# A change to a kernel

A Trainium2 kernel in raw Bass. Each change is traced through the code before it is run; then its result is given, and at the end why.

## The inputs

The reference program's inputs, by name, type and shape:

~~~text
r_dense_t: float32 [512, 256]
ids: int32 [512, 26]
tbl_0: float32 [1000, 64]
tbl_1: float32 [125000, 64]
tbl_2: float32 [1000, 64]
tbl_3: float32 [12500, 64]
tbl_4: float32 [12500, 64]
tbl_5: float32 [12500, 64]
tbl_6: float32 [1000, 64]
tbl_7: float32 [12500, 64]
tbl_8: float32 [1000, 64]
tbl_9: float32 [1250, 64]
tbl_10: float32 [125000, 64]
tbl_11: float32 [1250, 64]
tbl_12: float32 [1250, 64]
tbl_13: float32 [1000, 64]
tbl_14: float32 [1000, 64]
tbl_15: float32 [1250, 64]
tbl_16: float32 [1000, 64]
tbl_17: float32 [1250, 64]
tbl_18: float32 [125000, 64]
tbl_19: float32 [1000, 64]
tbl_20: float32 [1250, 64]
tbl_21: float32 [1000, 64]
tbl_22: float32 [12500, 64]
tbl_23: float32 [1000, 64]
tbl_24: float32 [1000, 64]
tbl_25: float32 [1000, 64]
W_top1: float32 [768, 512]
b_top1: float32 [512]
W_top2: float32 [512, 256]
b_top2: float32 [256]
W_top3: float32 [256, 1]
L0_rec_Wd: float32 [128, 256]
L0_rec_gd: float32 [128]
L0_rec_bd: float32 [128]
L0_rec_Ws: float32 [128, 64]
L0_rec_gs: float32 [128]
L0_rec_bs: float32 [128]
L0_rec_Wsi: float32 [32, 26]
L0_rec_gsi: float32 [32]
L0_rec_bsi: float32 [32]
L0_rec_Wl: float32 [512, 528]
L0_rec_gl: float32 [512]
L0_rec_bl: float32 [512]
~~~

## The kernel

This version passes the check below.

~~~python
from contextlib import ExitStack
import numpy as np
import concourse.bass as bass
from concourse import mybir
ALU = mybir.AluOpType
ACT = mybir.ActivationFunctionType
AX = mybir.AxisListType
F32 = mybir.dt.float32
I32 = mybir.dt.int32
P = 128
VOCAB = [1000, 125000, 1000, 12500, 12500, 12500, 1000, 12500, 1000, 1250, 125000, 1250, 1250, 1000,
         1000, 1250, 1000, 1250, 125000, 1000, 1250, 1000, 12500, 1000, 1000, 1000]
NF = len(VOCAB)
D = 64
EW = 128
PR = 32
B = 512
CHUNKS = B // P
HALF = P // 2
TILES = HALF * NF // P
QUARTERS = 4
QB = HALF // QUARTERS
SLOTS = CHUNKS * QUARTERS
SPAN = 6
MAXD = 512
USED = 384
DENSE = 256
H1 = 512
H2 = 256
BANDS = 4
BAND = PR // BANDS
MOMENTS = PR + 2
KU = USED // P
KD = DENSE // P
EPS = 1e-5
def pair_pieces():
    pieces, at = [], 0
    for band in (0, 1, 3, 2):
        pair, end = BAND * BAND * band, PR * BAND
        while pair < end:
            number = min(end - pair, P - at % P)
            pieces.append((at // P, at % P, band, pair, number))
            at, pair = at + number, pair + number
    assert at % P == 0
    return pieces
PIECES = pair_pieces()
KZ = PIECES[-1][0] + 1
MOVES = 16 * (len(PIECES) + 1)
def first_sample(t):
    return P * t // NF
def tiles_of(q):
    end = [-(-(q1 + 1) * QB * NF // P) for q1 in range(QUARTERS)]
    begin = end[q - 1] if q else 0
    return begin, end[q] - begin
def mix_parts(q):
    parts = []
    for t in range(TILES):
        lo = max(q * QB, first_sample(t))
        hi = min((q + 1) * QB, (P * (t + 1) - 1) // NF + 1)
        if lo < hi:
            parts.append((t, lo - first_sample(t), lo - q * QB, hi - lo))
    return parts
PACK = {}
for _name, _width in (("eye", P), ("ws", EW), ("wsi", PR), ("gs", 1), ("gd", 1), ("bd", 1),
                      ("gl", USED // P), ("bl", USED // P), ("b1", H1 // P), ("b2", H2 // P), ("w3", H2 // P)):
    _at = max([end for _, end in PACK.values()], default=0)
    PACK[_name] = (_at, _at + _width)
PACKED = max(end for _, end in PACK.values())
PAIR_PACK = {}
for _name, _width in (("gsi_p", KZ), ("gsi_c", KZ), ("bsi_p", KZ), ("bsi_c", KZ), ("gsi_m", 1), ("is_p", KZ * MOMENTS),
                      ("is_c", KZ * MOMENTS)):
    _at = max([end for _, end in PAIR_PACK.values()], default=0)
    PAIR_PACK[_name] = (_at, _at + _width)
PAIR_COLUMNS = max(end for _, end in PAIR_PACK.values())
def tower(nc, table, ids, offs, small, row_w, owner, dense_t, wd_t, pairs, wl, w1, w2, z_dram, s_dram, out):
    with ExitStack() as ctx:
        def sb(name, shape, dt=F32):
            return ctx.enter_context(nc.sbuf_tensor(name, shape, dt))
        def psum(name, shape):
            return ctx.enter_context(nc.psum_tensor(name, shape, F32))
        def sem(name):
            return ctx.enter_context(nc.semaphore(name))
        turn_ps = psum("turn_ps", [P, 512])
        quad_ps = psum("quad_ps", [P, 512])
        mix_ps = psum("mix_ps", [P, 512])
        dots_ps = psum("dots_ps", [P, 512])
        proj_ps = psum("proj_ps", [P, 2, 512])
        o_ps = psum("o_ps", [P, 512])
        o_turn_ps = psum("o_turn_ps", [P, 512])
        dense_ps = [o_ps[:], o_turn_ps[:], dots_ps[:], mix_ps[:]]
        bl_ps = o_turn_ps
        xsum_ps = proj_ps[:, 1, :]
        moment_ps = o_ps[0:MOMENTS, :]
        o_last_ps = turn_ps
        h1_ps = [quad_ps[:], mix_ps[:], proj_ps[:, 0, :], proj_ps[:, 1, :]]
        h2_ps = [o_ps[:], dots_ps[:]]
        y_ps = turn_ps[:, 0:CHUNKS]
        ids_sb = sb("ids_sb", [P, CHUNKS * TILES * 2], I32)
        offs_sb = sb("offs_sb", [P, CHUNKS * TILES * 2], I32)
        rows_sb = sb("rows_sb", [P, CHUNKS * TILES * 2], I32)
        e_rows = sb("e_rows", [P, TILES, 2 * D])
        e_unit = sb("e_unit", [P, TILES, 2 * D])
        e_cols = sb("e_cols", [P, 2, 4 * P])
        e_prod = sb("e_prod", [P, 4 * 2, D])
        var_n = sb("var_n", [P, 8])
        std_n = sb("std_n", [P, 8])
        rstd_n = sb("rstd_n", [P, 8])
        f_sb = sb("f_sb", [P, 2, 2, 512])
        y_sq = sb("y_sq", [P, 2 * QB, PR])
        var_p = sb("var_p", [P, 2 * QB])
        std_p = sb("std_p", [P, 2 * QB])
        rstd_p = sb("rstd_p", [P, 2 * QB])
        feats = sb("feats", [P, 2, 2 * QB, PR + 2])
        z_mine = sb("z_mine", [P, CHUNKS, PR + 1, PR])
        moments = sb("moments", [MOMENTS, CHUNKS, 4, PR])
        z_pairs = sb("z_pairs", [P, KZ, 4, PR])
        moment_cols = sb("moment_cols", [MOMENTS, P])
        z_last = sb("z_last", [P, KZ, 4, PR])
        moment_last = sb("moment_last", [MOMENTS, P])
        small_sb = sb("small_sb", [P, PACKED])
        eye_sb, ws_sb, wsi_sb, gs_sb, gd_sb, bd_sb, gl_sb, bl_sb, b1_sb, b2_sb, w3_sb = (
            small_sb[:, begin:end] for begin, end in PACK.values())
        pairs_sb = sb("pairs_sb", [P, PAIR_COLUMNS])
        gsi_p, gsi_c, bsi_p, bsi_c, gsi_m, is_p, is_c = (pairs_sb[:, begin:end] for begin, end in PAIR_PACK.values())
        wl_gain = sb("wl_gain", [P, KZ])
        wl_bias = sb("wl_bias", [P, KZ])
        pick_p = sb("pick_p", [P, KZ, MOMENTS])
        pick_c = sb("pick_c", [P, KZ, MOMENTS])
        pick = sb("pick", [P, KZ, MOMENTS])
        one_w = sb("one_w", [P, KZ])
        moment_w = sb("moment_w", [MOMENTS, MAXD])
        moment_mean = sb("moment_mean", [MOMENTS, 1])
        ones = sb("ones", [P, P])
        eps = sb("eps", [P, 1])
        mixw_sb = sb("mixw_sb", [P, TILES, SPAN, PR])
        row_w_sb = sb("row_w_sb", [P, TILES, PR])
        row_w_mean = sb("row_w_mean", [P, TILES])
        owner_sb = sb("owner_sb", [P, TILES, SPAN])
        wsi_mean = sb("wsi_mean", [NF, 1])
        wsi_c = sb("wsi_c", [NF, PR])
        ws_mean = sb("ws_mean", [D, 1])
        ws_c = sb("ws_c", [D, EW])
        ws_rows = sb("ws_rows", [EW, 2, D])
        ws_grows = sb("ws_grows", [EW, D])
        gram = sb("gram", [P, P])
        proj_w = sb("proj_w", [P, EW])
        dense_sb = sb("dense_sb", [P, KD, B])
        wd_sb = sb("wd_sb", [P, KD, EW])
        wd_mean = sb("wd_mean", [P, KD])
        wd_c = sb("wd_c", [P, KD, EW])
        x_sq = sb("x_sq", [P, B])
        x_std = sb("x_std", [P, B])
        x_rstd = sb("x_rstd", [P, B])
        x_unit = sb("x_unit", [P, B])
        x_sb = sb("x_sb", [P, B])
        wl_sb = sb("wl_sb", [P, KZ, MAXD])
        wl_mean = sb("wl_mean", [P, KZ])
        w1_sb = sb("w1_sb", [P, KU + KD, H1])
        w1_g = sb("w1_g", [P, KU, H1])
        b1_all = sb("b1_all", [P, H1 // P])
        w2_sb = sb("w2_sb", [P, H1 // P, H2])
        o_sq = sb("o_sq", [P, MAXD])
        o_var = sb("o_var", [P, 1])
        o_std = sb("o_std", [P, 1])
        o_rstd = sb("o_rstd", [P, 1])
        o_unit = sb("o_unit", [P, USED])
        o_sb = sb("o_sb", [P, KU, B])
        h1_dense = sb("h1_dense", [P, H1 // P, B])
        h1_sb = sb("h1_sb", [P, H1 // P, B])
        h2_sb = sb("h2_sb", [P, H2 // P, B])
        y_out = sb("y_out", [P, CHUNKS])
        ids_in, small_in, mixw_in, dense_in = sem("ids_in"), sem("small_in"), sem("mixw_in"), sem("dense_in")
        w1_in, wl_in, w2_in, out_done = sem("w1_in"), sem("wl_in"), sem("w2_in"), sem("out_done")
        pairs_in, w1_dense_in = sem("pairs_in"), sem("w1_dense_in")
        gathered = [sem(f"gathered{q}") for q in range(QUARTERS)]
        rows_ready = sem("rows_ready")
        consts = sem("consts")
        prep_dve, prep_pe, prep_act = sem("prep_dve"), sem("prep_pe"), sem("prep_act")
        turned, cols_ready, quad_done, var_ready, std_ready, unit_ready = (
            sem(n) for n in ("turned", "cols_ready", "quad_done", "var_ready", "std_ready", "unit_ready"))
        mixed, f_ready, projected, sq_ready, ssq_ready, stdp_ready = (
            sem(n) for n in ("mixed", "f_ready", "projected", "sq_ready", "ssq_ready", "stdp_ready"))
        y_ready, x_placed, dotted, z_saved, z_moved, z_last_moved = (
            sem(n) for n in ("y_ready", "x_placed", "dotted", "z_saved", "z_moved", "z_last_moved"))
        chain = sem("chain")
        prod_done, rstdn_done, rstdp_done = (sem(n) for n in ("prod_done", "rstdn_done", "rstdp_done"))
        xsum_done, xsum_saved, pick_ready, moment_done, moment_saved, moment_ready = (
            sem(n) for n in ("xsum_done", "xsum_saved", "pick_ready", "moment_done", "moment_saved", "moment_ready"))
        o_done, osq_done, ovar_done, ostd_done, orstd_done, o_scaled, o_turned, o_saved, x_ready, moments_ready = (
            sem(n) for n in ("o_done", "osq_done", "ovar_done", "ostd_done", "orstd_done", "o_scaled", "o_turned",
                             "o_saved", "x_ready", "moments_ready"))
        wl_summed, z_out = sem("wl_summed"), sem("z_out")
        bl_done, b1_ready, dense_done, dense_saved, wl_mean_ready, wl_ready, w1_ready, h1_summed = (
            sem(n) for n in ("bl_done", "b1_ready", "dense_done", "dense_saved", "wl_mean_ready", "wl_ready",
                             "w1_ready", "h1_summed"))
        h1_done, h1_ready, h2_done, h2_ready, top_done, y_done = (
            sem(n) for n in ("h1_done", "h1_ready", "h2_done", "h2_ready", "top_done", "y_done"))
        block = ctx.enter_context(nc.Block())
        def slots(eng, stages, extra=()):
            latest = max(late for late, _ in stages)
            def slot(chunk, q, s=None):
                for late, stage in stages:
                    if s is None or 0 <= s - late < SLOTS:
                        stage(chunk + (q - late) // QUARTERS, (q - late) % QUARTERS)
                for after, work in extra:
                    if s == after:
                        work()
            peeled = -(-latest // QUARTERS) * QUARTERS
            for s in range(peeled):
                slot(s // QUARTERS, s % QUARTERS, s)
            with eng.Fori(peeled // QUARTERS, CHUNKS) as chunk:
                for q in range(QUARTERS):
                    slot(chunk, q)
            for s in range(SLOTS, SLOTS + latest):
                slot(s // QUARTERS, s % QUARTERS, s)
        def wait(eng, semaphore, count):
            if not isinstance(count, int) or count > 0:
                eng.wait_ge(semaphore, count)
        def with_last(stage):
            def of_chunk(chunk, q):
                if q == QUARTERS - 1:
                    stage(chunk)
            return of_chunk
        def is_last(chunk):
            return isinstance(chunk, int) and chunk == CHUNKS - 1
        def in_loop(stage):
            return with_last(lambda chunk: None if isinstance(chunk, int) else stage(chunk))
        @block.sync
        def _(sp):
            sp.dma_start(ids_sb[:], ids).then_inc(ids_in, 16)
            sp.dma_start(offs_sb[:], offs).then_inc(ids_in, 16)
            sp.dma_start(small_sb[:], small).then_inc(small_in, 16)
            sp.dma_start(wd_sb[:], wd_t).then_inc(dense_in, 16)
            sp.dma_start(dense_sb[:], dense_t).then_inc(dense_in, 16)
            sp.dma_start(w1_sb[:, KU:KU + KD, :], w1[:, KU:KU + KD, :]).then_inc(w1_dense_in, 16)
            sp.dma_start(row_w_sb[:], row_w).then_inc(mixw_in, 16)
            sp.dma_start(owner_sb[:], owner).then_inc(mixw_in, 16)
            sp.dma_start(pairs_sb[:], pairs).then_inc(pairs_in, 16)
            sp.wait_ge(gathered[0], 32 * tiles_of(0)[1])
            sp.dma_start(w1_sb[:, 0:KU, :], w1[:, 0:KU, :]).then_inc(w1_in, 16)
            for q in range(1, QUARTERS):
                sp.wait_ge(gathered[q], 32 * tiles_of(q)[1])
                begin, end = (q - 1) * KZ // 3, q * KZ // 3
                sp.dma_start(wl_sb[:, begin:end, :], wl[:, begin:end, :]).then_inc(wl_in, 16)
            sp.dma_start(w2_sb[:], w2).then_inc(w2_in, 16)
            def write_z(chunk):
                sp.wait_ge(z_saved, chunk * QUARTERS + QUARTERS)
                mine = z_mine[:, bass.ds(chunk, 1), :, :]
                sp.dma_start(z_dram[bass.ds(chunk, 1), :, :, :].rearrange("s b p n -> p (s b) n"),
                             mine[:, :, 1:PR + 1, :].rearrange("p s (b c) g -> p (s b) (c g)", b=BANDS)).then_inc(z_out, 16)
                sp.dma_start(s_dram[bass.ds(chunk, 1), :, :].rearrange("s p g -> p (s g)"),
                             mine[:, :, 0, :].rearrange("p s g -> p (s g)")).then_inc(z_out, 16)
                sp.wait_ge(z_out, chunk * 32 + 32)
            def read_z(chunk, pairs_on_rows, semaphore):
                for t, row, band, pair, number in PIECES:
                    sp.dma_start(pairs_on_rows[row:row + number, t, :, :],
                                 z_dram[bass.ds(chunk, 1), band, :, :].rearrange(
                                     "s (k p) (c g) -> (s p c) k g", k=4, g=PR)[pair:pair + number, :, :]
                                 ).then_inc(semaphore, 16)
                sp.dma_start(moments[0:PR, bass.ds(chunk, 1), :, :].rearrange("p s k g -> p (s k) g"),
                             s_dram[bass.ds(chunk, 1), :, :].rearrange("s (k p) g -> p (s k) g", k=4)
                             ).then_inc(semaphore, 16)
            write_z(0)
            read_z(0, z_pairs, z_moved)
            with sp.Fori(1, CHUNKS - 1) as chunk:
                write_z(chunk)
                sp.wait_ge(o_done, chunk)
                sp.wait_ge(moments_ready, chunk)
                read_z(chunk, z_pairs, z_moved)
            write_z(CHUNKS - 1)
            read_z(CHUNKS - 1, z_last, z_last_moved)
            sp.wait_ge(y_done, 1)
            sp.dma_start(out, y_out[:]).then_inc(out_done, 16)
            sp.wait_ge(out_done, 16)
        @block.gpsimd
        def _(pool):
            pool.memset(ones[:], 1.0).then_inc(consts, 1)
            pool.memset(eps[:], EPS).then_inc(consts, 1)
            pool.memset(gram[:], 0.0).then_inc(consts, 1)
            pool.memset(proj_w[:], 0.0).then_inc(consts, 1)
            pool.memset(feats[:, :, :, 0], 1.0).then_inc(consts, 1)
            pool.wait_ge(rows_ready, 1)
            for chunk in range(CHUNKS):
                for q in range(QUARTERS):
                    wait(pool, unit_ready, QUARTERS * (chunk - 1) + q + 1)
                    t0, nt = tiles_of(q)
                    for t in range(t0, t0 + nt):
                        for ab in range(2):
                            col = (chunk * TILES + t) * 2 + ab
                            pool.indirect_dma_start(
                                out=e_rows[:, t, D * ab:D * (ab + 1)], out_offset=None, in_=table,
                                in_offset=bass.IndirectOffsetOnAxis(ap=rows_sb[:, col:col + 1], axis=0),
                            ).then_inc(gathered[q], 16)
        @block.tensor
        def _(pe):
            pe.wait_ge(small_in, 16)
            pe.wait_ge(consts, 5)
            pe.wait_ge(prep_dve, 2)
            pe.matmul(quad_ps[:, 0:PR], ones[0:NF, :], wsi_c[:], start=True, stop=True).then_inc(prep_pe, 1)
            pe.transpose(turn_ps[:, 0:D], ws_c[:], eye_sb[0:D, 0:D]).then_inc(prep_pe, 1)
            pe.wait_ge(prep_act, 2)
            pe.matmul(mix_ps[:, 0:D], ws_rows[:].rearrange("p a d -> p (a d)"), ws_rows[:, 0, :], start=True,
                      stop=True).then_inc(prep_pe, 1)
            pe.wait_ge(prep_act, 3)
            pe.transpose(dots_ps[0:D, 0:EW], ws_grows[:], eye_sb).then_inc(prep_pe, 1)
            pe.wait_ge(dense_in, 32)
            pe.wait_ge(prep_dve, 3)
            for j in range(KD):
                mm = pe.matmul(proj_ps[:, 0, :], wd_c[:, j, :], dense_sb[:, j, :], start=(j == 0), stop=(j == KD - 1))
            mm.then_inc(prep_pe, 1)
            def top_dense(j):
                for c in range(KD):
                    mm = pe.matmul(dense_ps[j], w1_sb[:, KU + c, P * j:P * (j + 1)], dense_sb[:, c, :],
                                   start=(c == 0), stop=(c == KD - 1))
                mm.then_inc(dense_done, 1)
            pe.wait_ge(w1_dense_in, 16)
            top_dense(0)
            pe.wait_ge(prep_act, 6)
            pe.matmul(proj_ps[:, 1, :], ones[:], x_sq[:], start=True, stop=True).then_inc(prep_pe, 1)
            for j in range(1, H1 // P):
                top_dense(j)
            def sum_x():
                pe.wait_ge(x_ready, 1)
                pe.matmul(xsum_ps, ones[:], x_sb[:], start=True, stop=True).then_inc(xsum_done, 1)
                pe.wait_ge(dense_saved, H1 // P)
            def top_bl():
                pe.wait_ge(w1_in, 16)
                for j in range(H1 // P):
                    for c in range(KU):
                        mm = pe.matmul(bl_ps[:, j:j + 1], w1_sb[:, c, P * j:P * (j + 1)], bl_sb[:, c:c + 1],
                                       start=(c == 0), stop=(c == KU - 1))
                mm.then_inc(bl_done, 1)
                pe.wait_ge(xsum_saved, 1)
            def weigh_moments(first, number):
                pe.wait_ge(wl_in, 16 * 3)
                pe.wait_ge(pick_ready, 1)
                for c in range(first, first + number):
                    mm = pe.matmul(moment_ps, pick[:, c, :], wl_sb[:, c, :], start=(c == 0), stop=(c == KZ - 1))
                if first + number == KZ:
                    mm.then_inc(moment_done, 1)
            def turn(chunk, q):
                t0, nt = tiles_of(q)
                s = chunk * QUARTERS + q
                pe.wait_ge(gathered[q], chunk * (32 * nt) + 32 * nt)
                wait(pe, cols_ready, s)
                for t in range(nt):
                    mm = pe.transpose(turn_ps[:, P * t:P * (t + 1)], e_rows[:, t0 + t, :], eye_sb)
                mm.then_inc(turned, 1)
            def mix(chunk, q):
                s = chunk * QUARTERS + q
                pe.wait_ge(unit_ready, s + 1)
                wait(pe, f_ready, 2 * s)
                for n, (t, lo, at, number) in enumerate(mix_parts(q)):
                    mm = pe.matmul(mix_ps[:, PR * at:PR * (at + number)], e_unit[:, t, :],
                                   mixw_sb[:, t, lo:lo + number, :].rearrange("k b p -> k (b p)"),
                                   start=(n == 0), stop=(n == len(mix_parts(q)) - 1), skip_group_check=True)
                mm.then_inc(mixed, 1)
            def quad(chunk, q):
                _, nt = tiles_of(q)
                s = chunk * QUARTERS + q
                pe.wait_ge(cols_ready, s + 1)
                wait(pe, var_ready, s)
                for t in range(nt):
                    mm = pe.matmul(quad_ps[:, P * t:P * (t + 1)], e_cols[:, q % 2, P * t:P * (t + 1)], gram[:],
                                   start=True, stop=True)
                mm.then_inc(quad_done, 1)
            def dots(chunk, q):
                s = chunk * QUARTERS + q
                pe.wait_ge(y_ready, 2 * s + 2)
                pe.wait_ge(x_placed, s + 1)
                wait(pe, z_saved, s)
                for g in range(2 * QB // 4):
                    for k in range(4):
                        f = feats[:, q % 2, 4 * g + k, :]
                        mm = pe.matmul(dots_ps[PR * k:PR * (k + 1), (PR + 1) * g:(PR + 1) * (g + 1)], f[:, 2:PR + 2],
                                       f[:, 0:PR + 1], start=True, stop=True)
                mm.then_inc(dotted, 1)
            def project(chunk, q):
                s = chunk * QUARTERS + q
                for ab in range(2):
                    wait(pe, y_ready, 2 * s - 1 + ab)
                    pe.wait_ge(f_ready, 2 * s + ab + 1)
                    pe.matmul(proj_ps[:, ab, :], proj_w[:], f_sb[:, q % 2, ab, :], start=True,
                              stop=True).then_inc(projected, 1)
            def linear(chunk, part=range(KZ + 1)):
                pe.wait_ge(wl_ready, KZ)
                pe.wait_ge(moment_ready, 1)
                if is_last(chunk):
                    pairs_on_rows, moments_on_rows, bank = z_last, moment_last, o_last_ps
                    pe.wait_ge(z_last_moved, MOVES)
                    pe.wait_ge(cols_ready, SLOTS)
                else:
                    pairs_on_rows, moments_on_rows, bank = z_pairs, moment_cols, o_ps
                    pe.wait_ge(z_moved, chunk * MOVES + MOVES)
                    wait(pe, o_scaled, chunk)
                for c in part:
                    if c < KZ:
                        pe.matmul(bank[:], pairs_on_rows[:, c, :, :].rearrange("p k g -> p (k g)"), wl_sb[:, c, :],
                                  start=(c == 0), stop=False)
                    else:
                        pe.wait_ge(moments_ready, chunk + 1)
                        pe.matmul(bank[:], moments_on_rows[:], moment_w[:], start=False, stop=True).then_inc(o_done, 1)
            def turn_o(chunk):
                pe.wait_ge(o_scaled, chunk + 1)
                wait(pe, o_saved, chunk)
                for j in range(KU):
                    mm = pe.transpose(o_turn_ps[:, P * j:P * (j + 1)], o_unit[:, P * j:P * (j + 1)], eye_sb)
                mm.then_inc(o_turned, 1)
            slots(pe, [(3, project), (1, quad), (0, turn), (2, mix), (4, dots), (8, in_loop(turn_o)), (7, in_loop(linear))],
                  extra=[(1, sum_x), (1, top_bl), (3, lambda: weigh_moments(0, 3)),
                         (4, lambda: weigh_moments(3, KZ - 3)), (SLOTS + 2, lambda: linear(CHUNKS - 2, range(0, 3)))])
            def top_1(j, first, number):
                for c in range(KU):
                    mm = pe.matmul(h1_ps[j][:, P * first:P * (first + number)], w1_g[:, c, P * j:P * (j + 1)],
                                   o_sb[:, c, P * first:P * (first + number)], start=(c == 0), stop=(c == KU - 1))
                return mm
            pe.wait_ge(w1_ready, 1)
            pe.wait_ge(w2_in, 16)
            pe.wait_ge(o_saved, CHUNKS - 2)
            linear(CHUNKS - 2, range(3, KZ + 1))
            for j in range(H1 // P):
                top_1(j, 0, CHUNKS - 2)
            turn_o(CHUNKS - 2)
            pe.wait_ge(o_saved, CHUNKS - 1)
            for j in range(H1 // P):
                top_1(j, CHUNKS - 2, 1).then_inc(h1_done, 1)
            linear(CHUNKS - 1)
            def top_2(first, number, turn):
                for c in range(H1 // P):
                    pe.wait_ge(h1_ready, H1 // P * turn + c + 1)
                    for j in range(H2 // P):
                        mm = pe.matmul(h2_ps[j][:, P * first:P * (first + number)], w2_sb[:, c, P * j:P * (j + 1)],
                                       h1_sb[:, c, P * first:P * (first + number)], start=(c == 0),
                                       stop=(c == H1 // P - 1), skip_group_check=True)
                        if c == H1 // P - 1:
                            mm.then_inc(h2_done, 1)
            def top_3(first, number, turn):
                pe.wait_ge(h2_ready, H2 // P * (turn + 1))
                for chunk in range(first, first + number):
                    for c in range(H2 // P):
                        mm = pe.matmul(y_ps[:, chunk:chunk + 1], h2_sb[:, c, P * chunk:P * (chunk + 1)], w3_sb[:, c:c + 1],
                                       start=(c == 0), stop=(c == H2 // P - 1))
                return mm
            pe.wait_ge(z_saved, SLOTS)
            top_2(0, CHUNKS - 1, 0)
            turn_o(CHUNKS - 1)
            pe.wait_ge(o_saved, CHUNKS)
            for j in range(H1 // P):
                top_1(j, CHUNKS - 1, 1).then_inc(h1_done, 1)
            top_3(0, CHUNKS - 1, 0)
            top_2(CHUNKS - 1, 1, 1)
            top_3(CHUNKS - 1, 1, 1).then_inc(top_done, 1)
        @block.scalar
        def _(act):
            act.wait_ge(consts, 5)
            act.activation(x_std[:, 0:1], eps[:, 0:1], ACT.Sqrt)
            act.wait_ge(small_in, 16)
            act.wait_ge(prep_pe, 1)
            for half in range(2):
                for ab in range(2):
                    last = act.copy(f_sb[D:P, half, ab, :].rearrange("p (b q) -> p b q", q=PR),
                                    quad_ps[D:P, 0:PR].unsqueeze(1).to_broadcast([P - D, QB, PR]))
            last.then_inc(prep_act, 1)
            act.wait_ge(prep_pe, 2)
            act.copy(ws_rows[:], turn_ps[:, 0:D].unsqueeze(1).to_broadcast([P, 2, D])).then_inc(prep_act, 1)
            act.activation(ws_grows[:], turn_ps[:, 0:D], ACT.Copy, scale=gs_sb[:, 0:1]).then_inc(prep_act, 1)
            act.wait_ge(prep_pe, 3)
            act.copy(gram[0:D, 0:D], mix_ps[0:D, 0:D])
            act.copy(gram[D:P, D:P], mix_ps[D:P, 0:D]).then_inc(prep_act, 1)
            act.wait_ge(prep_pe, 4)
            act.copy(proj_w[D:D + 1, :], ws_sb[D:D + 1, :])
            act.copy(proj_w[0:D, :], dots_ps[0:D, 0:EW]).then_inc(prep_act, 1)
            act.wait_ge(prep_pe, 5)
            act.activation(x_sq[:], proj_ps[:, 0, :], ACT.Square).then_inc(prep_act, 1)
            act.wait_ge(prep_pe, 6)
            act.activation(x_std[:], proj_ps[:, 1, :], ACT.Sqrt, bias=eps[:, 0:1], scale=1.0 / EW).then_inc(prep_act, 1)
            for j in range(H1 // P):
                act.wait_ge(dense_done, j + 1)
                act.copy(h1_dense[:, j, :], dense_ps[j]).then_inc(dense_saved, 1)
            def square(chunk, q):
                s = chunk * QUARTERS + q
                wait(act, ssq_ready, s)
                for ab in range(2):
                    act.wait_ge(projected, 2 * s + ab + 1)
                    act.activation(y_sq[:, QB * ab:QB * (ab + 1), :].rearrange("p b q -> p (b q)"),
                                   proj_ps[:, ab, :], ACT.Square).then_inc(sq_ready, 1)
            def save_cols(chunk, q):
                _, nt = tiles_of(q)
                s = chunk * QUARTERS + q
                act.wait_ge(turned, s + 1)
                wait(act, quad_done, s - 1)
                act.copy(e_cols[:, q % 2, 0:P * nt], turn_ps[:, 0:P * nt]).then_inc(cols_ready, 1)
            def save_f(chunk, q):
                s = chunk * QUARTERS + q
                act.wait_ge(mixed, s + 1)
                wait(act, projected, 2 * s - 2)
                for ab in range(2):
                    act.copy(f_sb[0:D, q % 2, ab, :], mix_ps[D * ab:D * (ab + 1), :]).then_inc(f_ready, 1)
            def root_n(chunk, q):
                s = chunk * QUARTERS + q
                act.wait_ge(var_ready, s + 1)
                act.activation(std_n[:], var_n[:], ACT.Sqrt, bias=eps[:, 0:1], scale=1.0 / EW).then_inc(std_ready, 1)
            def root_p(chunk, q):
                s = chunk * QUARTERS + q
                act.wait_ge(ssq_ready, s + 1)
                act.activation(std_p[:], var_p[:], ACT.Sqrt, bias=eps[:, 0:1], scale=1.0 / PR).then_inc(stdp_ready, 1)
            def place_x(chunk, q):
                s = chunk * QUARTERS + q
                act.wait_ge(x_ready, 1)
                wait(act, dotted, s - 1)
                x = x_sb[:].rearrange("p (s k q a i) -> p s k q a i", s=CHUNKS, k=4, q=QUARTERS, a=2)
                for ab in range(2):
                    src = x[:, bass.ds(chunk, 1), :, q, ab, :].rearrange("p s k i -> p (s i) k")
                    last = act.copy(feats[:, q % 2, QB * ab:QB * (ab + 1), 1].rearrange("p (i k) -> p i k", k=4), src)
                last.then_inc(x_placed, 1)
            def save_z(chunk, q):
                s = chunk * QUARTERS + q
                act.wait_ge(dotted, s + 1)
                n = 2 * QB // 4
                act.copy(z_mine[:, bass.ds(chunk, 1), :, n * q:n * (q + 1)].rearrange("p s c g -> p (s c) g"),
                         dots_ps[:, 0:(PR + 1) * n].rearrange("p (g c) -> p c g", c=PR + 1)).then_inc(z_saved, 1)
            def save_xsum():
                act.wait_ge(xsum_done, 1)
                act.copy(moments[PR:PR + 1, :, :, :].rearrange("p s k g -> p (s k g)"),
                         xsum_ps[PR:PR + 1, :]).then_inc(xsum_saved, 1)
            def save_moment_w():
                act.wait_ge(moment_done, 1)
                act.activation(moment_w[:], moment_ps, ACT.Copy, scale=gsi_m[0:MOMENTS, :]).then_inc(moment_saved, 1)
            def gain_wl(first, number):
                act.wait_ge(wl_mean_ready, 1)
                act.wait_ge(moment_done, 1)
                for c in range(first, first + number):
                    act.activation(wl_sb[:, c, :], wl_sb[:, c, :], ACT.Identity, bias=wl_bias[:, c:c + 1],
                                   scale=wl_gain[:, c:c + 1]).then_inc(wl_ready, 1)
            def gain_w1():
                act.wait_ge(w1_in, 16)
                for c in range(KU):
                    last = act.activation(w1_g[:, c, :], w1_sb[:, c, :], ACT.Copy, scale=gl_sb[:, c:c + 1])
                last.then_inc(w1_ready, 1)
            def take_moments(chunk):
                if is_last(chunk):
                    act.wait_ge(z_last_moved, MOVES)
                else:
                    act.wait_ge(z_moved, chunk * MOVES + MOVES)
                    wait(act, o_done, chunk)
                act.copy((moment_last if is_last(chunk) else moment_cols)[:],
                         moments[:, bass.ds(chunk, 1), :, :].rearrange("p s k g -> p (s k g)")
                         ).then_inc(moments_ready, 1)
            def square_o(chunk):
                act.wait_ge(o_done, chunk + 1)
                act.activation(o_sq[:], (o_last_ps if is_last(chunk) else o_ps)[:], ACT.Square).then_inc(osq_done, 1)
            def root_o(chunk):
                act.wait_ge(ovar_done, chunk + 1)
                act.activation(o_std[:], o_var[:], ACT.Sqrt, bias=eps[:, 0:1], scale=1.0 / MAXD).then_inc(ostd_done, 1)
            def scale_o(chunk):
                act.wait_ge(orstd_done, chunk + 1)
                act.activation(o_unit[:], (o_last_ps if is_last(chunk) else o_ps)[:, 0:USED], ACT.Copy, scale=o_rstd[:, 0:1]).then_inc(o_scaled, 1)
            def save_o(chunk):
                act.wait_ge(o_turned, chunk + 1)
                act.copy(o_sb[:, :, :].rearrange("p j (s b) -> p j s b", b=P)[:, :, bass.ds(chunk, 1), :],
                         o_turn_ps[:, 0:USED].rearrange("p (j s b) -> p j s b", s=1, b=P)).then_inc(o_saved, 1)
            slots(act, [(8, in_loop(square_o)), (2, root_n), (3, square), (3, root_p), (8, in_loop(root_o)),
                        (8, in_loop(scale_o)), (0, save_cols), (3, place_x), (2, save_f), (4, save_z), (8, in_loop(save_o)),
                        (6, with_last(lambda chunk: None if is_last(chunk) else take_moments(chunk)))],
                  extra=[(1, save_xsum), (2, gain_w1), (5, save_moment_w), (5, lambda: gain_wl(0, 1)),
                         (6, lambda: gain_wl(1, 2)), (7, lambda: gain_wl(3, KZ - 3))])
            def relu_1(first, number, turn):
                for j in range(H1 // P):
                    act.wait_ge(h1_summed, H1 // P * turn + j + 1)
                    at = slice(P * first, P * (first + number))
                    act.activation(h1_sb[:, j, at], h1_dense[:, j, at], ACT.Relu,
                                   bias=b1_all[:, j:j + 1]).then_inc(h1_ready, 1)
            def relu_2(first, number, turn):
                for j in range(H2 // P):
                    act.wait_ge(h2_done, H2 // P * turn + j + 1)
                    at = slice(P * first, P * (first + number))
                    act.activation(h2_sb[:, j, at], h2_ps[j][:, at], ACT.Relu, bias=b2_sb[:, j:j + 1]).then_inc(h2_ready, 1)
            square_o(CHUNKS - 2)
            root_o(CHUNKS - 2)
            scale_o(CHUNKS - 2)
            save_o(CHUNKS - 2)
            take_moments(CHUNKS - 1)
            relu_1(0, CHUNKS - 1, 0)
            square_o(CHUNKS - 1)
            root_o(CHUNKS - 1)
            scale_o(CHUNKS - 1)
            save_o(CHUNKS - 1)
            relu_2(0, CHUNKS - 1, 0)
            relu_1(CHUNKS - 1, 1, 1)
            relu_2(CHUNKS - 1, 1, 1)
            act.wait_ge(top_done, 1)
            act.copy(y_out[:], y_ps).then_inc(y_done, 1)
        @block.vector
        def _(dve):
            links = [0]
            def link(instruction):
                links[0] += 1
                instruction.then_inc(chain, 1)
                dve.wait_ge(chain, links[0])
            def centre(out, in_, mean, width):
                link(dve.tensor_reduce(mean, in_, AX.X, ALU.add))
                link(dve.tensor_scalar(mean, mean, 1.0 / width, None, ALU.mult))
                return dve.tensor_tensor(out, in_, mean.unsqueeze(2).to_broadcast(list(in_.shape)), ALU.subtract)
            dve.wait_ge(ids_in, 32)
            dve.tensor_tensor(rows_sb[:], ids_sb[:], offs_sb[:], ALU.add).then_inc(rows_ready, 1)
            dve.wait_ge(small_in, 16)
            centre(ws_c[:].unsqueeze(1), ws_sb[0:D, :].unsqueeze(1), ws_mean[:], EW).then_inc(prep_dve, 1)
            centre(wsi_c[:].unsqueeze(1), wsi_sb[0:NF, :].unsqueeze(1), wsi_mean[:], PR).then_inc(prep_dve, 1)
            dve.wait_ge(dense_in, 32)
            centre(wd_c[:], wd_sb[:], wd_mean[:], EW).then_inc(prep_dve, 1)
            dve.memset(var_n[:], 1.0)
            dve.memset(moments[PR:MOMENTS, :, :, :], 1.0)
            dve.wait_ge(mixw_in, 32)
            link(centre(row_w_sb[:], row_w_sb[:], row_w_mean[:], PR))
            wide = [P, TILES, SPAN, PR]
            dve.tensor_tensor(mixw_sb[:], row_w_sb[:].unsqueeze(2).to_broadcast(wide),
                              owner_sb[:].unsqueeze(3).to_broadcast(wide), ALU.mult).then_inc(prep_dve, 1)
            dve.wait_ge(prep_act, 7)
            link(dve.reciprocal(x_rstd[:], x_std[:]))
            link(dve.tensor_tensor(x_unit[:], proj_ps[:, 0, :], x_rstd[:], ALU.mult))
            dve.tensor_scalar(x_sb[:], x_unit[:], gd_sb[:, 0:1], bd_sb[:, 0:1], ALU.mult, ALU.add).then_inc(x_ready, 1)
            def variance_p(chunk, q):
                s = chunk * QUARTERS + q
                wait(dve, stdp_ready, s)
                for ab in range(2):
                    dve.wait_ge(sq_ready, 2 * s + ab + 1)
                    last = dve.tensor_reduce(var_p[:, QB * ab:QB * (ab + 1)], y_sq[:, QB * ab:QB * (ab + 1), :], AX.X,
                                             ALU.add)
                last.then_inc(ssq_ready, 1)
            def variance_n(chunk, q):
                t0, nt = tiles_of(q)
                s = chunk * QUARTERS + q
                dve.wait_ge(quad_done, s + 1)
                wait(dve, std_ready, s)
                dve.wait_ge(gathered[q], chunk * (32 * nt) + 32 * nt)
                dve.tensor_tensor(e_prod[:, 0:2 * nt, :].rearrange("p a d -> p (a d)"), quad_ps[:, 0:P * nt],
                                  e_rows[:, t0:t0 + nt, :].rearrange("p t d -> p (t d)"), ALU.mult).then_inc(prod_done, 1)
                dve.wait_ge(prod_done, s + 1)
                dve.tensor_reduce(var_n[:, 0:2 * nt], e_prod[:, 0:2 * nt, :], AX.X, ALU.add).then_inc(var_ready, 1)
            def norm_p(chunk, q):
                s = chunk * QUARTERS + q
                wide = [P, QB, PR]
                dve.wait_ge(stdp_ready, s + 1)
                dve.reciprocal(rstd_p[:], std_p[:]).then_inc(rstdp_done, 1)
                dve.wait_ge(rstdp_done, s + 1)
                wait(dve, dotted, s - 1)
                for ab in range(2):
                    dve.tensor_tensor(feats[:, q % 2, QB * ab:QB * (ab + 1), 2:PR + 2],
                                      proj_ps[:, ab, :].rearrange("p (b q) -> p b q", q=PR),
                                      rstd_p[:, QB * ab:QB * (ab + 1)].unsqueeze(2).to_broadcast(wide),
                                      ALU.mult).then_inc(y_ready, 1)
            def norm_n(chunk, q):
                t0, nt = tiles_of(q)
                s = chunk * QUARTERS + q
                dve.wait_ge(std_ready, s + 1)
                dve.reciprocal(rstd_n[:], std_n[:]).then_inc(rstdn_done, 1)
                dve.wait_ge(rstdn_done, s + 1)
                wait(dve, mixed, s - QUARTERS + 1 + (q < QUARTERS - 1))
                dve.tensor_tensor(e_unit[:, t0:t0 + nt, :].rearrange("p t (a d) -> p (t a) d", d=D),
                                  e_rows[:, t0:t0 + nt, :].rearrange("p t (a d) -> p (t a) d", d=D),
                                  rstd_n[:, 0:2 * nt].unsqueeze(2).to_broadcast([P, 2 * nt, D]),
                                  ALU.mult).then_inc(unit_ready, 1)
            def sum_b1():
                dve.wait_ge(bl_done, 1)
                dve.tensor_tensor(b1_all[:], bl_ps[:, 0:H1 // P], b1_sb, ALU.add).then_inc(b1_ready, 1)
            def mean_wl(first, number):
                dve.wait_ge(wl_in, 16 * 3)
                dve.tensor_reduce(wl_mean[:, first:first + number], wl_sb[:, first:first + number, :], AX.X,
                                  ALU.add).then_inc(wl_summed, 1)
                if first + number == KZ:
                    dve.wait_ge(wl_summed, 2)
                    link(dve.tensor_scalar(wl_mean[:], wl_mean[:], -1.0 / MAXD, None, ALU.mult))
                    dve.tensor_tensor(wl_bias[:], wl_mean[:], wl_gain[:], ALU.mult).then_inc(wl_mean_ready, 1)
            def choose_moments():
                dve.wait_ge(pairs_in, 16)
                shape = [P, KZ, MOMENTS]
                link(dve.tensor_tensor(pick_p[:], is_p.rearrange("p (k m) -> p k m", m=MOMENTS),
                                       bsi_c.unsqueeze(2).to_broadcast(shape), ALU.mult))
                link(dve.tensor_tensor(pick_c[:], is_c.rearrange("p (k m) -> p k m", m=MOMENTS),
                                       bsi_p.unsqueeze(2).to_broadcast(shape), ALU.mult))
                link(dve.tensor_tensor(pick[:], pick_p[:], pick_c[:], ALU.add))
                link(dve.tensor_tensor(one_w[:], bsi_p, bsi_c, ALU.mult))
                dve.tensor_scalar(pick[:, :, MOMENTS - 1], one_w[:], float(EW), None, ALU.mult).then_inc(pick_ready, 1)
                link(dve.tensor_tensor(wl_gain[:], gsi_p, gsi_c, ALU.mult))
            def centre_moment_w():
                dve.wait_ge(moment_saved, 1)
                link(dve.tensor_reduce(moment_mean[:], moment_w[:], AX.X, ALU.add))
                link(dve.tensor_scalar(moment_mean[:], moment_mean[:], 1.0 / MAXD, None, ALU.mult))
                dve.tensor_scalar(moment_w[:], moment_w[:], moment_mean[:, 0:1], None,
                                  ALU.subtract).then_inc(moment_ready, 1)
            def variance_o(chunk):
                dve.wait_ge(osq_done, chunk + 1)
                dve.tensor_reduce(o_var[:], o_sq[:], AX.X, ALU.add).then_inc(ovar_done, 1)
            def invert_o(chunk):
                dve.wait_ge(ostd_done, chunk + 1)
                dve.reciprocal(o_rstd[:], o_std[:]).then_inc(orstd_done, 1)
            slots(dve, [(2, norm_n), (8, in_loop(variance_o)), (3, variance_p), (8, in_loop(invert_o)), (3, norm_p),
                        (1, variance_n)],
                  extra=[(1, choose_moments), (1, sum_b1), (3, lambda: mean_wl(0, 3)), (4, lambda: mean_wl(3, KZ - 3)),
                         (5, centre_moment_w)])
            def add_dense(first, number, turn):
                for j in range(H1 // P):
                    dve.wait_ge(h1_done, H1 // P * turn + j + 1)
                    at = slice(P * first, P * (first + number))
                    dve.tensor_tensor(h1_dense[:, j, at], h1_ps[j][:, at], h1_dense[:, j, at],
                                      ALU.add).then_inc(h1_summed, 1)
            variance_o(CHUNKS - 2)
            invert_o(CHUNKS - 2)
            add_dense(0, CHUNKS - 1, 0)
            variance_o(CHUNKS - 1)
            invert_o(CHUNKS - 1)
            add_dense(CHUNKS - 1, 1, 1)
def kernel(**inputs):
    import concourse.bacc as bacc
    from concourse.bass_utils import run_bass_kernel_spmd
    a = {k: np.asarray(v) for k, v in inputs.items()}
    def by_partition(m):
        return np.ascontiguousarray(m.reshape(-1, P, m.shape[1]).transpose(1, 0, 2))
    def columns(v):
        return np.ascontiguousarray(v.reshape(-1, P).T)
    order = np.arange(B).reshape(CHUNKS, 2, QUARTERS, QB // 4, 4).transpose(0, 4, 2, 1, 3).reshape(-1)
    small = np.zeros((P, PACKED), np.float32)
    def put(name, v):
        begin, end = PACK[name]
        small[:v.shape[0], begin:end] = v
    put("eye", np.eye(P, dtype=np.float32))
    put("ws", np.concatenate([a["L0_rec_Ws"].T, a["L0_rec_bs"][None]]))
    put("wsi", a["L0_rec_Wsi"].T)
    put("gs", columns(a["L0_rec_gs"]))
    put("gd", columns(a["L0_rec_gd"]))
    put("bd", columns(a["L0_rec_bd"]))
    put("gl", columns(a["L0_rec_gl"][:USED]))
    put("bl", columns(a["L0_rec_bl"][:USED]))
    put("b1", columns(a["b_top1"]))
    put("b2", columns(a["b_top2"]))
    put("w3", columns(a["W_top3"][:, 0]))
    row = np.arange(TILES * P).reshape(TILES, P)
    sample, feature = row // NF, row % NF
    starts = np.concatenate([[0], np.cumsum(VOCAB)[:-1]]).astype(np.int32)
    offs = np.broadcast_to(starts[feature].T[:, None, :, None], (P, CHUNKS, TILES, 2)).reshape(P, -1)
    ids = a["ids"].reshape(CHUNKS, 2, TILES, P).transpose(3, 0, 2, 1).reshape(P, -1)
    row_w = a["L0_rec_Wsi"].T[feature].transpose(1, 0, 2)
    first = np.array([first_sample(t) for t in range(TILES)])[:, None]
    owner = ((sample - first)[:, :, None] == np.arange(SPAN)).astype(np.float32).transpose(1, 0, 2)
    p_of, c_of = np.zeros((P, KZ), int), np.zeros((P, KZ), int)
    for t, row, band, pair, number in PIECES:
        p_of[row:row + number, t] = np.arange(pair, pair + number) // BAND
        c_of[row:row + number, t] = np.arange(pair, pair + number) % BAND + BAND * band
    wl = np.zeros((P, KZ, MAXD), np.float32)
    valid = c_of <= p_of
    wl[valid] = a["L0_rec_Wl"].T[(p_of * (p_of + 1) // 2 + c_of)[valid]]
    moment_of = np.where(c_of == 0, PR, c_of - 1)
    unit = np.ones(1, np.float32)
    gains = np.concatenate([a["L0_rec_gsi"], unit, unit])
    biases = np.concatenate([a["L0_rec_bsi"], 0 * unit])
    gains_m = np.zeros((P, 1), np.float32)
    gains_m[:MOMENTS, 0] = gains
    moment = np.arange(MOMENTS)
    pairs = np.concatenate([gains[p_of], gains[moment_of], biases[p_of], biases[moment_of], gains_m,
                            (p_of[:, :, None] == moment).astype(np.float32).reshape(P, -1),
                            (moment_of[:, :, None] == moment).astype(np.float32).reshape(P, -1)], axis=1)
    w1 = a["W_top1"]
    arrays = {
        "table": np.concatenate([a[f"tbl_{n}"] for n in range(NF)]),
        "ids": np.ascontiguousarray(ids),
        "offs": np.ascontiguousarray(offs),
        "small": small,
        "row_w": np.ascontiguousarray(row_w),
        "owner": np.ascontiguousarray(owner),
        "dense_t": by_partition(np.ascontiguousarray(a["r_dense_t"][order].T)),
        "wd_t": by_partition(np.ascontiguousarray(a["L0_rec_Wd"].T)),
        "pairs": pairs,
        "wl": wl,
        "w1": by_partition(np.concatenate([w1[:USED], w1[MAXD:]])),
        "w2": by_partition(a["W_top2"]),
    }
    nc = bacc.Bacc("TRN2", target_bir_lowering=False, num_devices=1)
    args = [nc.dram_tensor(f"{name}_dram", v.shape, mybir.dt.from_np(v.dtype), kind="ExternalInput").ap()
            for name, v in arrays.items()]
    args.append(nc.dram_tensor("z_dram", (CHUNKS, BANDS, P, BAND * PR), F32).ap())
    args.append(nc.dram_tensor("s_dram", (CHUNKS, P, PR), F32).ap())
    args.append(nc.dram_tensor("out_dram", (P, CHUNKS), F32, kind="ExternalOutput").ap())
    tower(nc, *args)
    r = run_bass_kernel_spmd(nc, [{f"{name}_dram": v for name, v in arrays.items()}], core_ids=[0])
    y = np.empty((B, 1), np.float32)
    y[order, 0] = r.results[0]["out_dram"].T.reshape(-1)
    return y
~~~

## The check

Each version is built for the chip and then run in the instruction-level simulator with its race detector on. The run must end, and the outputs must be finite and agree with the reference within bounds. A version can fail by a data race, a semaphore race, a deadlock, NaN or inf, wrong values, a read of memory that it has not written, or a refusal by the build. The simulator fills memory that was never written with NaN and refuses most reads of bytes that still belong to an earlier tile.

## Change 1, to the kernel above

~~~diff
--- before.py
+++ after.py
@@ -406,9 +406,6 @@
                 for j in range(KU):
                     mm = pe.transpose(o_turn_ps[:, P * j:P * (j + 1)], o_unit[:, P * j:P * (j + 1)], eye_sb)
                 mm.then_inc(o_turned, 1)
-            slots(pe, [(3, project), (1, quad), (0, turn), (2, mix), (4, dots), (8, in_loop(turn_o)), (7, in_loop(linear))],
-                  extra=[(1, sum_x), (1, top_bl), (3, lambda: weigh_moments(0, 3)),
-                         (4, lambda: weigh_moments(3, KZ - 3)), (SLOTS + 2, lambda: linear(CHUNKS - 2, range(0, 3)))])
             def top_1(j, first, number):
                 for c in range(KU):
                     mm = pe.matmul(h1_ps[j][:, P * first:P * (first + number)], w1_g[:, c, P * j:P * (j + 1)],
@@ -417,16 +414,25 @@
             pe.wait_ge(w1_ready, 1)
             pe.wait_ge(w2_in, 16)
             pe.wait_ge(o_saved, CHUNKS - 2)
+            def top_1_early():
+                pe.wait_ge(w1_ready, 1)
+                pe.wait_ge(o_saved, CHUNKS - 2)
+                pe.wait_ge(var_ready, SLOTS)
+                top_1(0, 0, CHUNKS - 2)
+            slots(pe, [(3, project), (1, quad), (0, turn), (2, mix), (4, dots), (8, in_loop(turn_o)), (7, in_loop(linear))],
+                  extra=[(1, sum_x), (1, top_bl), (3, lambda: weigh_moments(0, 3)),
+                         (4, lambda: weigh_moments(3, KZ - 3)), (SLOTS + 1, top_1_early),
+                         (SLOTS + 2, lambda: linear(CHUNKS - 2, range(0, 3)))])
             linear(CHUNKS - 2, range(3, KZ + 1))
-            for j in range(H1 // P):
+            for j in range(1, H1 // P):
                 top_1(j, 0, CHUNKS - 2)
             turn_o(CHUNKS - 2)
             pe.wait_ge(o_saved, CHUNKS - 1)
             for j in range(H1 // P):
                 top_1(j, CHUNKS - 2, 1).then_inc(h1_done, 1)
             linear(CHUNKS - 1)
-            def top_2(first, number, turn):
-                for c in range(H1 // P):
+            def top_2(first, number, turn, part=range(H1 // P)):
+                for c in part:
                     pe.wait_ge(h1_ready, H1 // P * turn + c + 1)
                     for j in range(H2 // P):
                         mm = pe.matmul(h2_ps[j][:, P * first:P * (first + number)], w2_sb[:, c, P * j:P * (j + 1)],
@@ -442,13 +448,15 @@
                                        start=(c == 0), stop=(c == H2 // P - 1))
                 return mm
             pe.wait_ge(z_saved, SLOTS)
-            top_2(0, CHUNKS - 1, 0)
+            top_2(0, CHUNKS - 1, 0, range(0, 2))
             turn_o(CHUNKS - 1)
+            top_2(0, CHUNKS - 1, 0, range(2, 3))
             pe.wait_ge(o_saved, CHUNKS)
             for j in range(H1 // P):
                 top_1(j, CHUNKS - 1, 1).then_inc(h1_done, 1)
+            top_2(0, CHUNKS - 1, 0, range(3, 4))
+            top_2(CHUNKS - 1, 1, 1)
             top_3(0, CHUNKS - 1, 0)
-            top_2(CHUNKS - 1, 1, 1)
             top_3(CHUNKS - 1, 1, 1).then_inc(top_done, 1)
         @block.scalar
         def _(act):
@@ -585,8 +593,8 @@
             root_o(CHUNKS - 1)
             scale_o(CHUNKS - 1)
             save_o(CHUNKS - 1)
+            relu_1(CHUNKS - 1, 1, 1)
             relu_2(0, CHUNKS - 1, 0)
-            relu_1(CHUNKS - 1, 1, 1)
             relu_2(CHUNKS - 1, 1, 1)
             act.wait_ge(top_done, 1)
             act.copy(y_out[:], y_ps).then_inc(y_done, 1)
~~~

### Trace

1. The diff, hunk by hunk.
   - Hunk 1 deletes the tensor engine's `slots(pe, ...)` call after `turn_o`.
   - Hunk 2 adds `top_1_early` (waits on `w1_ready`, `o_saved`, `var_ready`; writes `h1_ps[0]`, which is `quad_ps`). It puts `slots(pe, ...)` after it with a new extra at SLOTS + 1, starts the later `top_1` loop at j = 1, and gives `top_2` a `part` argument.
   - Hunk 3 splits `top_2(0, CHUNKS - 1, 0)` into c = 0,1, then c = 2, then c = 3. It moves `top_2(CHUNKS - 1, 1, 1)` before `top_3(0, ...)`. This touches `h2_ps` (`o_ps`, `dots_ps`) and `y_ps` (`turn_ps`).
   - Hunk 4 moves the scalar engine's `relu_1(CHUNKS - 1, 1, 1)` ahead of `relu_2(0, CHUNKS - 1, 0)`.

2. What now stands in front of the tensor engine's `slots`? After the preparation matmuls, the defs emit nothing. The next emitted lines are unchanged context: `pe.wait_ge(w1_ready, 1)`, `pe.wait_ge(w2_in, 16)`, `pe.wait_ge(o_saved, CHUNKS - 2)`. They are outside `top_1_early`, and `slots(pe, ...)` comes after them. Before the change they followed `slots`. So the tensor engine must see `w1_ready` >= 1 and `o_saved` >= 2 before its first `turn`.

3. Who increments `w1_ready`? Only the scalar engine's `gain_w1`, through `last.then_inc(w1_ready, 1)`, an extra with key 2. It is emitted at the end of `slot(0, 2, 2)`. The scalar engine must first finish s = 0 and s = 1 and the s = 2 stages.

4. Can the scalar engine get to its `slots` at all? Its preparation needs `prep_pe` 1 to 6 and `dense_done` 1 to 4. The tensor engine issues all of those before the moved waits: two increments after `prep_dve` >= 2, then the third, fourth and fifth, `top_dense(0)`, the sixth, and `top_dense(1..3)`. `prep_act` 2, 3 and 6 come from scalar lines that need only earlier `prep_pe` values. This part still runs, so the scalar engine reaches s = 0.

5. Scalar engine at s = 0. Stages run only if 0 <= s - late < 16, so only `(0, save_cols)` runs; root_n is at 2, square at 3, the others later. `save_cols(0, 0)` begins with `act.wait_ge(turned, 1)`. No extra has key 0.

6. Who increments `turned`? Only `turn`, by `mm.then_inc(turned, 1)`, called solely from the tensor engine's `slots`. Its first call would be s = 0, behind the wait on `w1_ready`. The cycle is: tensor engine waits for `w1_ready` >= 1, which comes at scalar s = 2; scalar engine waits for `turned` >= 1 at its s = 0, which comes after the tensor wait. Both counters stay at 0.

7. Could another engine break the cycle? The gather queue does chunk 0 with no wait, since QUARTERS * (0 - 1) + q + 1 is at most 0, then needs `unit_ready` >= 1. That needs `norm_n(0, 0)` on the vector engine, hence `std_ready`, then `var_ready`, then `quad_done`, which `quad` raises inside the tensor engine's `slots`. The vector engine also stops at s = 1 in `variance_n(0, 0)` on `quad_done` >= 1. The sync queue brings w1, wl and w2 after the chunk 0 gathers, so `w2_in` reaches 16. It then stops in `write_z(0)` on `z_saved` >= 4, which needs `dots`. No unblocked instruction increments `w1_ready` or `turned`.

8. The third wait is a second cycle of its own. `o_saved` rises only in `save_o`, which waits on `o_turned` >= 1 from `turn_o(0)`. That call is in the same tensor `slots`, in the Fori with chunk = 2 at q = 3. Even with `w1_ready` met, `o_saved` >= 2 before `slots` could not be.

9. `top_1_early` taken alone, as if reached. At s = 17 the tensor engine has issued quad 15 (late 1, s = 16). `var_ready` >= 16 means `variance_n` 15 has read `quad_ps`, since the product is awaited before the reduce. `o_saved` >= 2 covers chunks 0 and 1 of `o_sb`, columns 0:256. Nothing else writes `quad_ps` before `add_dense`. `add_dense(0, 3, 0)` reads bank j = 0 after `h1_done` >= 1, raised by the later `top_1(0, 2, 1)`. This place would be sound.

10. The `top_2` split, as if reached. c = 0, 1, 2, 3 each still wait for `h1_ready` c + 1, `start=(c == 0)` occurs once, and `turn_o(3)` writes `o_turn_ps`, a different bank. `top_1(j, 3, 1)` goes to the `h1_ps` banks. The accumulation groups of `h2_ps` are not disturbed. `relu_1(3, 1, 1)` waits for `h1_summed` 5 to 8, fed by `top_1(j, 3, 1)`, which precedes c = 3 on the tensor queue. So it does not need `h2_done`, and this reordering adds no cycle.

11. `top_2(3, 1, 1)` before `top_3(0, 3, 0)`, as if reached. Previously `pe.wait_ge(h2_ready, 2)` in `top_3` stood between `relu_2(0, 3, 0)` reading `h2_ps[j][:, 0:384]` and writes to columns 384:512 of the same banks. Now the only waits are `h1_ready` 5 to 8, raised by `relu_1(3, 1, 1)`, which precedes `relu_2(0, ...)` on the scalar queue. The tensor engine's writes to `o_ps` and `dots_ps` could overlap the scalar engine's reads. The Trainium skill's PSUM page makes any two engines in one bank and quadrant at once a collision, disjoint columns included. This is a second, real fault, but it stands far behind the stop.

12. The `top_3` columns: `turn_ps` was last read by `scale_o(3)`, before `save_o(3)`, and the tensor engine has awaited `o_saved` >= 4. No fault there.

13. Weighing. The cycle of steps 2 to 6 involves no timing choice: it closes on every schedule at the first turn of the pipeline, before any changed memory access is issued. Instructions before it are those of the passing version, in the same order. The bank conflict of step 11 cannot be reached. The forecast is a hang, with the tensor engine on `w1_ready` and the scalar engine on `turned`.

Verdict before the run: it deadlocks (chance of passing: 2 in 100).

### Result

The version deadlocked.

~~~text
DeadlockException: Deadlock detected!
simulate(): machine quiescent with 9 timeline(s) still parked — deadlock:
  Core 0: ACT waits for PE, PE waits for ACT.
  The program has branches, so an instruction said to be still to come may never run.
  Core 0: ACT is stuck at I-1479 (TensorCopy, kernel.py:500): turned (Sem119) is 0 and must be >= 1. PE I-534 (Matmult, kernel.py:347) would add 1, but comes 5 instructions after I-529, where PE is stuck; 11 more instructions would add to it.
  Core 0: PE is stuck at I-529 (EventSemaphore, just before kernel.py:347): w1_ready (Sem165) is 0 and must be >= 1. ACT I-1495 (Activation, kernel.py:546) would add 1, but comes 10 instructions after I-1479, where ACT is stuck.
  Core 0: DVE is stuck at I-2003 (EventSemaphore, just before kernel.py:644): quad_done (Sem121) is 0 and must be >= 1. PE I-539 (Matmult, kernel.py:364) would add 1, but comes 9 instructions after I-529, where PE is stuck; 11 more instructions would add to it.
  Core 0: SP is stuck at I-71 (DMACopy, kernel.py:249): z_saved (Sem134) is 0 and must be >= 4. ACT I-1533 (TensorCopy, kernel.py:528) would add 1, but comes 33 instructions after I-1479, where ACT is stuck; 11 more instructions would add to it.
  Core 0: PL is stuck at I-257 (RegisterMove, just before kernel.py:290): unit_ready (Sem124) is 0 and must be >= 1. DVE I
~~~

## Trying a fix

Step 6 names the cycle: PE stops at I-529 with `w1_ready` 0, and ACT at I-1479 with `turned` 0. PL's line is cut. Repair must put `slots` before those waits; `top_1_early` repeats two, leaving `w2_in`. Step 11's bank conflict needs `h2_ready` >= 2 before `top_2(CHUNKS - 1, 1, 1)`.

~~~diff
--- before.py
+++ after.py
@@ -412,7 +412,4 @@
                                    o_sb[:, c, P * first:P * (first + number)], start=(c == 0), stop=(c == KU - 1))
                 return mm
-            pe.wait_ge(w1_ready, 1)
-            pe.wait_ge(w2_in, 16)
-            pe.wait_ge(o_saved, CHUNKS - 2)
             def top_1_early():
                 pe.wait_ge(w1_ready, 1)
@@ -424,4 +421,5 @@
                          (4, lambda: weigh_moments(3, KZ - 3)), (SLOTS + 1, top_1_early),
                          (SLOTS + 2, lambda: linear(CHUNKS - 2, range(0, 3)))])
+            pe.wait_ge(w2_in, 16)
             linear(CHUNKS - 2, range(3, KZ + 1))
             for j in range(1, H1 // P):
@@ -456,4 +454,5 @@
                 top_1(j, CHUNKS - 1, 1).then_inc(h1_done, 1)
             top_2(0, CHUNKS - 1, 0, range(3, 4))
+            pe.wait_ge(h2_ready, H2 // P)
             top_2(CHUNKS - 1, 1, 1)
             top_3(0, CHUNKS - 1, 0)
~~~

The first `turn` no longer waits for its own consequences. At s = 17, `top_1_early` needs `save_o(1)` from scalar s = 15 and `variance_n` 15 from vector s = 16, both reachable. The new `h2_ready` >= 2 needs `relu_2(0, ...)`, behind `relu_1(3, 1, 1)`, whose `h1_done` 5 to 8 precede it on the tensor queue. `o_saved` >= 4 implies `h1_summed` >= 4 before banks are rewritten. Some risk remains in the split `top_2` groups. Chance of passing: 90 in 100.

The patched version passed the check.

The run bears out that the deadlock is gone, and the patch cures it: `w1_ready` and `o_saved` are no longer awaited before `slots`, and the early `top_1` stays. The `h2_ready` hunk was not run alone, so step 11's conflict is not proven by the run; the patched version was not run on a chip. That wait gives up overlapping `top_2(CHUNKS - 1, 1, 1)` with `relu_2(0, CHUNKS - 1, 0)`. Moving `top_3(0, CHUNKS - 1, 0)` back before that call would also supply it.

## Why change 1 failed

Each engine follows its own stream in order, as the code lays it out, so two waits close a cycle when each awaited increment lies behind the other engine's wait. Before the change the three waits followed `slots`, and the tensor engine's part of the pipeline, on which `w1_ready` and `o_saved` depend, had already been issued; `w2_in` does not depend on it. A chip would hang as well, because these are the kernel's own semaphore waits.

The trace in hindsight. The forecast was right, and steps 2 to 6 decided it. The message also bears out step 7 for `quad_done`, `z_saved` and `unit_ready`. In step 5, "the others later" holds only as later than s = 0, since `save_f` is at 2 and `root_p` and `place_x` are at 3; its conclusion stands. Step 9 goes too far in "Nothing else writes `quad_ps` before `add_dense`": `top_1(0, CHUNKS - 2, 1)` writes columns 256:384 first, which does not change its conclusion. The failing run stops before step 11's place. The patched version guards that place, so its pass neither confirms nor refutes the conflict; that rests on the code and the PSUM rule named in the step.

To carry over. When code is moved behind waits on one engine, list the waits that now precede it and check that no count they ask for depends, directly or through other engines, on any part of the moved code.
